# Filler matrix products on the tensor engine in the layer-0 edge loop

A Trainium2 kernel in raw Bass, reviewed for correctness before it was run.

## The reference

~~~python
import numpy as np
import jax
import jax.numpy as jnp
def _softmax(x, axis=-1):
    return jax.nn.softmax(x, axis=axis)
def _gelu(x):
    return jax.nn.gelu(x, approximate=True)
def _silu(x):
    return jax.nn.silu(x)
def _sigmoid(x):
    return jax.nn.sigmoid(x)
def _layernorm(x, axis=-1, eps=1e-05):
    m = jnp.mean(x, axis=axis, keepdims=True)
    v = jnp.var(x, axis=axis, keepdims=True)
    return (x - m) / jnp.sqrt(v + eps)
def _scatter_add(tgt, idx, src, axis=0):
    return tgt.at[idx].add(src)
def _segment_sum(src, seg, n):
    return jax.ops.segment_sum(src, seg, n)
kernel_name = 'mk_gnn_resnorm_d2_gnn_r8_ac1039'
def setup_inputs(seed: int=0):
    np.random.seed(seed)
    _w = jnp.asarray
    def _rec_inputs():
        import jax
        import jax.numpy as jnp
        _gk = jax.random.key(seed)
        x = -0.0009044 + 1 * jax.random.normal(jax.random.fold_in(_gk, 1), (12500, 32), jnp.float32)
        src = jax.random.randint(jax.random.fold_in(_gk, 2), (400000,), 0, 12500, jnp.int32)
        dst = jax.random.randint(jax.random.fold_in(_gk, 3), (400000,), 0, 12500, jnp.int32)
        _o = jnp.argsort(dst, stable=True)
        src = src[_o]
        dst = dst[_o]
        edge_attr_32 = -9.77346e-05 + 0.999888 * jax.random.normal(jax.random.fold_in(_gk, 12), (400000, 32), jnp.float32)
        return (x, src, dst, edge_attr_32)
    x, src, dst, edge_attr_32 = _rec_inputs()
    def _L0_gnn_setup():
        import jax, jax.numpy as jnp
        import numpy as np
        N_NODES = 6250
        N_EDGES = 200000
        D_FEAT = 32
        key = jax.random.key(seed)
        k1, k2, k3, k4 = jax.random.split(key, 4)
        node_feat = jax.random.normal(k1, (N_NODES, D_FEAT), dtype=jnp.float32)
        edge_feat = jax.random.normal(k2, (N_EDGES, D_FEAT), dtype=jnp.float32)
        eps = jnp.zeros((1,), dtype=jnp.float32)
        src = jax.random.randint(k3, (N_EDGES,), 0, N_NODES, dtype=jnp.int64)
        dst = jax.random.randint(k4, (N_EDGES,), 0, N_NODES, dtype=jnp.int64)
        return {'node_feat': node_feat, 'edge_feat': edge_feat, 'eps': eps, 'src': src, 'dst': dst}
    _L0_gnn_all = _L0_gnn_setup()
    _L0_gnn_in = {k: v for k, v in _L0_gnn_all.items() if k in ('eps',)}
    del _L0_gnn_all
    def _L1_gnn_setup():
        import jax, jax.numpy as jnp
        import numpy as np
        N_NODES = 12500
        key = jax.random.key(seed)
        k1, k2, k3 = jax.random.split(key, 3)
        node_f = jax.random.normal(k1, (N_NODES, 32), dtype=jnp.float32)
        src = jax.random.randint(k2, (200000,), 0, N_NODES, dtype=jnp.int64)
        dst = jax.random.randint(k3, (200000,), 0, N_NODES, dtype=jnp.int64)
        return {'node_f': node_f, 'src': src, 'dst': dst}
    _L1_gnn_all = _L1_gnn_setup()
    _L1_gnn_in = {k: v for k, v in _L1_gnn_all.items() if k in ()}
    del _L1_gnn_all
    return {'x': x, 'src': src, 'dst': dst, 'edge_attr_32': edge_attr_32, 'L0_gnn_eps': _L0_gnn_in['eps']}
def reference(x, src, dst, edge_attr_32, L0_gnn_eps):
    import jax
    import jax.numpy as jnp
    def _L0_gnn_ref(node_feat, edge_feat, eps, src, dst):
        import jax, jax.numpy as jnp
        import numpy as np
        N_NODES = 6250
        N_EDGES = 200000
        D_FEAT = 32
        m = jax.nn.relu(node_feat[src] + edge_feat)
        neigh = jax.ops.segment_sum(m, dst, num_segments=node_feat.shape[0])
        return (1.0 + eps[0]) * node_feat + neigh
    def _L1_gnn_ref(node_f, src, dst):
        import jax, jax.numpy as jnp
        import numpy as np
        N_NODES = 12500
        n = node_f.shape[0]
        ones = jnp.ones(src.shape[0], dtype=node_f.dtype)
        out_deg = jnp.clip(jax.ops.segment_sum(ones, src, num_segments=n), 1.0)
        in_deg = jnp.clip(jax.ops.segment_sum(ones, dst, num_segments=n), 1.0)
        x = node_f * jax.lax.rsqrt(out_deg)[:, None]
        agg = jax.ops.segment_sum(x[src], dst, num_segments=n)
        return agg * jax.lax.rsqrt(in_deg)[:, None]
    x = _layernorm(x + _L0_gnn_ref(x, edge_attr_32, L0_gnn_eps, src, dst), axis=-1)
    x = _layernorm(x + _L1_gnn_ref(x, src, dst), axis=-1)
    return x
_drawn_inputs = setup_inputs
def setup_inputs(seed=0):
    import zlib
    import numpy as np
    out = dict(_drawn_inputs(seed))
    spreads = {}
    factors = {}
    for name, (base, spread) in spreads.items():
        noise = np.random.default_rng([zlib.crc32(name.encode()), seed]).standard_normal(out[name].shape)
        drawn = base * np.exp(spread * noise) if base else spread * noise
        out[name] = jnp.asarray(drawn.astype(out[name].dtype))
    for name, factor in factors.items():
        out[name] = (out[name] * factor).astype(out[name].dtype)
    return out
~~~

## The kernel before

This version passed the check below.

Parts that the change does not touch are left out, as marked.

~~~python
import concourse.bass as bass
from concourse import mybir
from contextlib import ExitStack
F32, BF16, F16, I32, U32 = mybir.dt.float32, mybir.dt.bfloat16, mybir.dt.float16, mybir.dt.int32, mybir.dt.uint32
ALU = mybir.AluOpType
ACT = mybir.ActivationFunctionType
AX = mybir.AxisListType
P = 128
PARTS = 3
SPAN = 5
LN_EPS = 1e-5
ROUND = 12582912.0
def build(nc, x, src, dst, edge, eps, out, table, x1):
    N, D = x.shape
    E = src.shape[0]
    J = 25
    GE = P * J
    G = E // GE
    W = P
    X = 32
    L = X - 1
    WD = 108
    Y = 512 - WD
    YQ = Y // 4
    C = -(-N // P)
    DE = D + 1
    D3 = PARTS * D
    TAIL = N - (P - 1) * C
    JA = 13
    R = X + D3
    BANDS = [(0, P - 16), (P - 16, P - 1)]
    NC = G
    TP = 100
    JT = GE // TP
    KEYS = C * SPAN
    CH = 8
    CC, CS = C // 2, CH * SPAN
    HB = JT // CH - 1
    BT, LT = HB * CH, CH
    BP, CP, LP = BT // 2, CH // 2, LT // 2
    HT = [JT // 2, JT - JT // 2]
    HS = [n * SPAN for n in HT]
# ... lines 43 to 47 left out
    stash = [nc.dram_tensor(f"stash{k}", ((NC + 1) // 2, P, HB, 2, CC * CS), BF16, kind="Internal").ap() for k in range(2)]
    degree_d = nc.dram_tensor("degree_d", (L * Y,), F32, kind="Internal").ap()
    with ExitStack() as ctx:
        def allocators(stack):
            return (lambda name, shape, dt=F32: stack.enter_context(nc.sbuf_tensor(name, shape, dt)),
                    lambda name: stack.enter_context(nc.psum_tensor(name, [P, 512], F32)))
        sb, pb = allocators(ctx)
        def sem(name):
            return ctx.enter_context(nc.semaphore(name))
# ... lines 57 to 60 left out
        low = sb("low", [P, 2])
        ident = sb("ident", [P, P])
        fold = sb("fold", [D3, D])
        fold_r = sb("fold_r", [R, DE])
        ones = sb("ones", [P, 1])
        ones_row = sb("ones_row", [1, P])
        iota_bank = pb("iota_ps")
        row_words = iota_bank[:, 0:KEYS // 2]
        iota_ps = row_words.bitcast(F16)
        eps_t = sb("eps_t", [P, 1])
# ... lines 71 to 103 left out
        V, A, PE = Tally(s_v), Tally(s_a), Tally(s_pe)
# ... lines 105 to 136 left out
        with nc.Block() as block:
# ... lines 138 to 143 left out
            def _(ve):
# ... lines 145 to 159 left out
                n = V(ve.tensor_scalar(high[:, :], high[:, :], ROUND, ROUND, ALU.add, ALU.subtract))
                V(ve.tensor_scalar(ident[:, :], iota[:, :], col[:, 0:1], None, ALU.is_equal))
                ve.wait_ge(s_v, n)
                for q, m in enumerate((D, SPAN)):
# ... lines 164 to 173 left out
        def layer_0():
# ... lines 175 to 196 left out
            with ExitStack() as own:
# ... lines 198 to 230 left out
                built = [own.enter_context(nc.psum_tensor(f"built{k}", [P, 2, 512], F32)) for k in range(2)]
# ... lines 232 to 255 left out
                IN = 64
                TB = 512 // NC
                ROUNDS = [(what, t, min(TB, JT - t)) for what in range(2) for t in range(0, JT, TB)]
                HALVES = [(0, JA), (JA, J)]
# ... lines 260 to 294 left out
                def prepare_pe(te):
                    te.wait_ge(s_v, n_first)
                    PE(te.transpose(misc[0:JT, 0:NC], c_first[:, :], ident[0:NC, 0:NC]))
                    te.wait_ge(s_v, n_keys)
                    for k, (what, t, m) in enumerate(ROUNDS):
                        if k >= 2:
                            te.wait_ge(s_a, k - 1)
                        for q in range(m):
                            turned = (c_hi, c_key)[what][:, t + q, :]
                            last = te.transpose(turn[k % 2][0:TP, q * NC:(q + 1) * NC], turned, ident[0:NC, 0:NC])
                        PE(last)
                    te.wait_ge(s_v, n_base)
                    PE(te.matmul(spread[:, 0:G], ones_row[:, :], first[0:1, :], start=True, stop=True))
                    te.wait_ge(s_v, n_bad)
                    for h in range(2):
                        te.matmul(misc[0:HS[h], h * NC:(h + 1) * NC], pick[:, h, 0:HS[h]], first[:, :], start=True, stop=True)
                    PE(te.matmul(misc[0:1, 2 * NC:2 * NC + 1], bad[:, :], ones[0:NC, :], start=True, stop=True))
                def part(n, h):
                    j0, j1 = HALVES[h]
# ... lines 314 to 316 left out
                with nc.Block() as block:
# ... lines 318 to 363 left out
                                                        s_lo[:, j0:j1, 0:1].to_broadcast([P, j1 - j0, L]), ALU.is_equal)
                            if isinstance(g, int) and g == 0:
                                ve.wait_ge(s_a, len(ROUNDS))
                                ve.wait_ge(s_v, n_ready)
                                tables(0, 0)
                                chunk(0, 0, 0)
                            def sums_out():
                                ve.wait_ge(z_agg, g - 1)
                                ve.tensor_tensor(degree[:, :], degree[:, :], agg_degree, ALU.add)
                                ve.tensor_copy(taken[:, :], agg).then_inc(z_taken, 1)
                            if isinstance(g, int) and g == G:
                                ve.wait_ge(z_part2[1], g - 1)
                                indices()
                                sums_out()
                                ve.wait_ge(z_idx[3], g)
                                dst_hot(0)
                                hi_hot(0)
                                hi_hot(1)
                                dst_hot(1)
                                lo_hot(1)
                                add(0)
                                left(0)
                                for k in range(2):
                                    ve.wait_ge(z_stash[k], (NC + 1 - k) // 2 * 16)
                                ve.memset(x_0[P - 32:P, TAIL:C, :], 0.0).then_inc(z_clear, 1)
                                last_part(0)
                                lo_hot(0).then_inc(z_hot, 1)
                                add(1)
                                left(1)
                                last_part(1)
                            else:
                                if sends(g):
                                    add(0)
                                if builds(g):
                                    chunk(g, k, 1)
                                if sends(g):
                                    left(0)
                                    indices()
                                if adds(g):
                                    sums_out()
                                if builds(g):
                                    chunk(g, k, 2)
                                if sends(g):
                                    last_part(0)
                                    ve.wait_ge(z_idx[3], g)
                                    dst_hot(0)
                                    add(1)
                                    hi_hot(0)
                                    left(1)
                                    lo_hot(0).then_inc(z_hot, 1)
                                    hi_hot(1)
                                    lo_hot(1)
                                    dst_hot(1)
                                    last_part(1)
                            if adds(g):
                                base = ve.value_load(first_i[0:1, bass.ds(g - 2, 1)], min_val=0, max_val=N - 1)
                                ve.wait_ge(z_folded, g - 1)
                                window = acc[:, bass.ds(base, WD)]
                                ve.tensor_tensor(window, window, folded, ALU.add)
                                ve.tensor_reduce(counted[D:DE, bass.ds(g - 2, 1)], folded[D:DE, :], AX.X, ALU.add).then_inc(z_acc, 1)
                            if not isinstance(g, int) or g + 1 < G:
                                tables(g + 1, 1 - k)
                                chunk(g + 1, 1 - k, 0)
                        turns(ve, step)
                        ve.wait_ge(z_acc, G)
                        n = V(ve.tensor_reduce(count[D:DE, :], counted[D:DE, :], AX.X, ALU.add))
                        ve.wait_ge(s_v, n)
                        V(ve.tensor_scalar(lost[D:DE, :], count[D:DE, :], float(E), None, ALU.not_equal))
                    @block.sync
                    def _(sp):
                        def load_ids(g, slot, n, s):
                            for p0, p1 in [(0, P - 1), (P - 1, P)]:
                                for ids, ids_d in ((src, src_t), (dst, dst_t)):
                                    sp.dma_start(ids_d[p0:p1, slot:slot + n, :],
                                                 ids[bass.ds(g * GE, n * GE)].rearrange("(k p j) -> p k j", k=n, j=J)[p0:p1]).then_inc(s, 16)
                        def load_edge(g, slot, n, s_e):
                            sp.dma_start(edge_t[:, slot:slot + n, :, :].rearrange("p k j d -> p k (j d)"),
                                         edge[bass.ds(g * GE, n * GE), :].rearrange("(k p j) d -> p k (j d)", k=n, j=J)).then_inc(s_e, 16)
                        load_ids(0, 0, 1, z_in0)
                        sp.dma_start(c_dst.rearrange("g j p -> g (j p)"), dst.rearrange("(g e) -> g e", e=GE)).then_inc(s_prep[0], 16)
                        sp.dma_start(c_src.rearrange("g j p -> g (j p)"), src.rearrange("(g e) -> g e", e=GE)).then_inc(s_prep[1], 16)
                        load_ids(1, 1, 1, z_in[0])
                        load_edge(0, 0, 1, z_edge0)
                        load_edge(1, 1, 1, z_edge[0])
                        load_ids(2, 2, 2, z_in[1])
                        load_edge(2, 2, 2, z_edge[1])
                        sp.dma_start(eps_t[:, :], eps.unsqueeze(0).to_broadcast([P, 1])).then_inc(s_x, 16)
                        def step(g, slot, u):
                            if slot % 2 == 0 and (not isinstance(g, int) or 2 <= g < G - 2):
                                sp.wait_ge(z_copy[1], g)
                                sp.sem_inc(s_mark, 1)
                                sp.wait_ge(z_idx[3], g)
                                n = 1 if isinstance(g, int) and g + 3 == G else 2
                                load_ids(g + 2, (slot + 2) % 4, n, z_in[1 - slot // 2])
                                load_edge(g + 2, (slot + 2) % 4, n, z_edge[1 - slot // 2])
                            if builds(g):
                                sp.wait_ge(z_counts[BP - 1], g + 1)
                                sp.dma_start(stash[slot % 2][bass.ds(u * 2 + slot // 2, 1), :, :, :, :].squeeze(0).rearrange("p q h x -> p (q h x)"),
                                             stage[:, slot % 2, :, :, :].rearrange("p q c d -> p (q c d)")).then_inc(z_stash[slot % 2], 16)
                        turns(sp, step)
                        for k in range(2):
                            sp.wait_ge(z_stash[k], (NC + 1 - k) // 2 * 16)
                        sp.wait_ge(z_clear, 1)
                        for p0, p1 in BANDS:
                            sp.dma_start(x_0[p0:p1, :, :].rearrange("p c d -> p (c d)"),
                                         x[p0 * C:p1 * C, :].rearrange("(p c) d -> p (c d)", c=C)).then_inc(s_x, 16)
                        sp.dma_start(x_0[P - 1:P, 0:TAIL, :].rearrange("p c d -> p (c d)"),
                                     x[(P - 1) * C:N, :].rearrange("(p c) d -> p (c d)", p=1)).then_inc(s_x, 16)
                    @block.gpsimd
                    def _(gp):
                        for h in range(2):
                            gp.iota(pick_i[:, h, :], [[1, max(HT)], [0, SPAN]], base=h * HT[0], channel_multiplier=0).then_inc(s_const, 1)
                        def step(g, slot, u):
                            if builds(g):
                                loaded(gp, z_in, z_in0, slot, u + 1, IN)
                                gp.sem_inc(s_mark, 1)
                                if not isinstance(g, int) or g >= 4:
                                    gp.wait_ge(z_sum[1], g - 3)
                                    gp.sem_inc(s_mark, 1)
                                if not isinstance(g, int) or g >= 5:
                                    gp.wait_ge(z_agg, g - 1)
                                    gp.sem_inc(s_mark, 1)
                                gathers(gp, 0, J, x[:, :], rows[:, slot, :, :], src_t[:, slot, :], z_rows[slot])
                        turns(gp, step)
                    @block.scalar
                    def _(sc):
                        for k, (what, t, m) in enumerate(ROUNDS):
                            sc.wait_ge(s_pe, k + 2)
                            A(sc.activation(hk_all[:, what, t:t + m, :],
                                            turn[k % 2][0:TP, 0:m * NC].rearrange("p (t g) -> p t g", g=NC), ACT.Copy))
                        def step(g, slot, u):
                            prev = (slot + 3) % 4
                            def copy(h):
                                j0, j1 = HALVES[h]
                                if h == 0:
                                    loaded(sc, z_edge, z_edge0, prev, loads(slot, u), 16)
                                if h == 1 or adds(g):
                                    sc.wait_ge(z_part2[1 - h], g - 1 + h)
                                sc.activation(half(h), edge_t[:, prev, j0:j1, :], ACT.Copy).then_inc(z_copy[h], 1)
                            def first_part(h):
                                sc.wait_ge(z_sum[h], g)
                                if h == 0 and adds(g):
                                    sc.wait_ge(z_agg, g - 1)
                                sc.activation(part(0, h), half(h), ACT.Relu).then_inc(z_part0[h], 1)
                            def second_part(h):
                                sc.wait_ge(z_left[h], g)
                                sc.activation(part(1, h), half(h), ACT.Copy).then_inc(z_part1[h], 1)
                            def evict(n0, n1):
                                if not builds(g):
                                    return
                                for n in range(n0, n1):
                                    q, d0 = n // CP, n % CP * 2 * SPAN
                                    if n == 0 and not (isinstance(g, int) and g < 2):
                                        sc.wait_ge(z_stash[slot % 2], (u * 2 + slot // 2) * 16)
                                    sc.wait_ge(z_built[n], g + 1)
                                    sc.activation(stage[:, slot % 2, q, :, d0:d0 + 2 * SPAN].rearrange("p c (b d) -> p b c d", b=2),
                                                  built[n % 2][:, :, 0:KEYS].rearrange("p b (c d) -> p b c d", d=SPAN), ACT.Copy).then_inc(z_counts[n], 1)
                            if sends(g):
                                copy(0)
                            evict(0, 1)
                            if sends(g):
                                first_part(0)
                            evict(1, 2)
                            if sends(g):
                                second_part(0)
                            evict(2, 5)
                            if sends(g):
                                copy(1)
                            evict(5, 6)
                            if sends(g):
                                first_part(1)
                            evict(6, 7)
                            if sends(g):
                                second_part(1)
                            evict(7, BP)
                        turns(sc, step)
                    @block.tensor
                    def _(te):
                        te.wait_ge(s_v, n_const)
                        prepare_pe(te)
                        def step(g, slot, u):
                            def fold_sums():
                                if adds(g):
                                    te.wait_ge(z_taken, g - 1)
                                    te.matmul(folded, fold_r[:, :], taken[:, :], start=True, stop=True).then_inc(z_folded, 1)
                            def sum_up(j0, j1):
                                if not sends(g):
                                    return
                                for j in range(j0, j1):
                                    if j == 0:
                                        te.wait_ge(z_hot, g)
                                    if j == JA:
                                        te.wait_ge(z_part2[1], g)
                                    last = te.matmul(agg_bank[:, :], msg[:, j, :], hot[:, j, :], start=(j == 0), stop=(j == J - 1))
                                if j1 == J:
                                    last.then_inc(z_agg, 1)
                            if not builds(g):
                                fold_sums()
                                sum_up(0, J)
                                return
                            for n in range(BP):
                                if n == 2 * CP:
                                    fold_sums()
                                r = (slot * HB + n // CP) % 2
                                if n % CP == 0:
                                    te.wait_ge(z_chunk[n // CP], g + 1)
                                if n >= 2:
                                    te.wait_ge(z_counts[n - 2], g + 1)
                                elif not (isinstance(g, int) and g == 0):
                                    te.wait_ge(z_counts[BP + n - 2], g)
                                for b in range(2):
                                    t = n % CP * 2 + b
                                    last = te.matmul(built[n % 2][:, b, 0:KEYS], b_hot[:, r, t, :], key_hot[:, r, t, :], start=True, stop=True)
                                last.then_inc(z_built[n], 1)
                                if n >= BP - 3:
                                    sum_up((n - BP + 3) * 3, (n - BP + 4) * 3)
                            sum_up(9, J)
                        turns(te, step)
                general_sums(0, x[:, :], J, DE, (src_t, dst_t, rows, quot, hot[:, :, 0:W], agg_bank[:, 0:W]), edge_t, msg[:, :, X:R], msg[:, :, 0:1])
        n_first = n_keys = n_base = n_bad = n_ready = 0
        def layer_1():
            LAST = NC + 1
            pairs = NC // 2 - 1
            def each(engine, step, last):
                step(1, 1, 0)
                with engine.Fori(0, pairs) as i:
                    for slot in range(2):
                        step(i * 2 + (2 + slot), slot, i + 1)
                for k in range(2 + 2 * pairs, last + 1):
                    step(k, k % 2, k // 2)
            def within(k, lo, hi):
                return not isinstance(k, int) or lo <= k <= hi
            with ExitStack() as own:
                sb, pb = allocators(own)
                src_t = sb("src_1", [P, 1, J1], I32)
                dst_t = sb("dst_1", [P, 1, J1], I32)
                rows = sb("rows_1", [P, 1, J1, D3], BF16)
                rel = sb("rel_1", [P, J1])
                dst_hot = sb("dst_hot_1", [P, J1, W], BF16)
                hk_g = sb("hk_g1", [TP, 2, 2, LT, 2], F16)
                hi_hot = sb("hi_hot_1", [TP, 2, LT, P], BF16)
                key_hot = big[0:TP, 2 * C * D:2 * C * D + LT * KEYS].bitcast(BF16).rearrange("p (s t m) -> p s t m", s=2, t=LT)
                prod = sb("prod", [D3, JT * SPAN])
                slots = sb("slots", [HS[0], 2, PARTS, D], BF16)
                slot_left = sb("slot_left", [HS[0], 2, D])
                place_hot = sb("place_hot", [HS[0], 2, WD], BF16)
                built = [own.enter_context(nc.psum_tensor(f"built_1{k}", [P, 2, 512], F32)) for k in range(2)]
                sums = [pb(f"applied{k}") for k in range(2)]
                applied = [bank[0:D3, 0:JT * SPAN] for bank in sums]
                agg = sums[0][A1:A1 + D, 0:W]
                small = pb("small")
                slot_ps = small[0:HS[0], 0:2 * D].rearrange("s (h d) -> s h d", d=D)
                put = small[A1:A1 + D, 2 * D:2 * D + WD]
                l_keys = sem("l_keys")
                l_chunk = sem("l_chunk")
                l_part = sem("l_part")
                l_place = sem("l_place")
                l_moved = sem("l_moved")
                l_root = sem("l_root")
                l_rin = sem("l_rin")
                l_built = sem("l_built")
                l_half = sem("l_half")
                l_slot = sem("l_slot")
                l_put = sem("l_put")
                l_counts = sem("l_counts")
                l_prod = sem("l_prod")
                y = x_0
                sq = big[:, C * D:2 * C * D].rearrange("p (c d) -> p c d", d=D)
                stat = sb("stat0", [P, C])
                var = sb("var0", [P, C])
                scale = sb("scale0", [P, C])
                turn = [sums[0], sums[1], small]
                degree_ps = built[1][:, 1, :]
                degree_t = sb("degree_t", [YQ, 4, X])
                f_turn = sem("f_turn")
                f_used = sem("f_used")
                f_eps = sem("f_eps")
                f_count = sem("f_count")
                f_turned = sem("f_turned")
                f_degree_d = sem("f_degree_d")
                f_degree = sem("f_degree")
                f_root = sem("f_root")
                f_stat = sem("f_stat")
                f_centred = sem("f_centred")
                f_squares = sem("f_squares")
                f_var = sem("f_var")
                f_dev = sem("f_dev")
                f_scale = sem("f_scale")
                f_left = sem("f_left")
                f_part = sem("f_part")
                f_table = sem("f_table")
                def part_of(h, n):
                    c0, c1 = PART[h]
                    return x_parts[:, c0:c1, n * D:(n + 1) * D]
                def build_first(te, n):
                    if n >= 2:
                        te.wait_ge(l_counts, n - 1)
                    for b in range(2):
                        t = 2 * n + b
                        last = te.matmul(built[n % 2][:, b, 0:KEYS], hi_hot[:, 0, t, :], key_hot[:, 0, t, :], start=True, stop=True)
                    last.then_inc(l_built, 1)
                def copy_first(sc, n):
                    d0 = n * 2 * SPAN
                    sc.wait_ge(l_built, n + 1)
                    sc.activation(counts[:, 0, HB, :, d0:d0 + 2 * SPAN].rearrange("p c (b d) -> p b c d", b=2),
                                  built[n % 2][:, :, 0:KEYS].rearrange("p b (c d) -> p b c d", d=SPAN), ACT.Copy).then_inc(l_counts, 1)
                def normalize_pe(te):
                    for q in range(4):
                        last = te.transpose(degree_ps[0:YQ, q * X:(q + 1) * X], degree[:, q * YQ:(q + 1) * YQ], ident[0:X, 0:X])
                    last.then_inc(f_count, 1)
                    for k, (c0, n) in enumerate(FR):
                        if k >= 3:
                            te.wait_ge(f_used, k - 2)
                        for t in range(n):
                            last = te.transpose(turn[k % 3][:, t * DE:(t + 1) * DE], acc[:, c0 + t:c0 + t + (P - 1) * C + 1:C], ident[0:DE, 0:DE])
                        last.then_inc(f_turn, 1)
                        if 3 <= k < 3 + LP:
                            if k == 3:
                                te.wait_ge(l_chunk, 1)
                                te.wait_ge(f_turned, 2)
                            build_first(te, k - 3)
                    te.wait_ge(f_used, len(FR))
                def normalize_dve(ve, chunk):
                    def sums(k):
                        c0, n = FR[k]
                        bank = turn[k % 3][:, 0:n * DE].rearrange("p (t m) -> p t m", m=DE)
                        ve.wait_ge(f_turn, k + 1)
                        ve.scalar_tensor_tensor(y[:, c0:c0 + n, :], x_0[:, c0:c0 + n, :], eps_t[:, 0:1], bank[:, :, 0:D], ALU.mult, ALU.add)
                        ve.tensor_scalar(r_in[:, c0:c0 + n], bank[:, :, D], 1.0, None, ALU.max).then_inc(f_used, 1)
                    def mean(h):
                        c0, c1 = PART[h]
                        ve.wait_ge(f_used, (CUT, len(FR))[h])
                        ve.tensor_reduce(stat[:, c0:c1], y[:, c0:c1, :], AX.X, ALU.add).then_inc(f_stat, 1)
                        ve.wait_ge(f_stat, 2 * h + 1)
                        ve.tensor_scalar(stat[:, c0:c1], stat[:, c0:c1], 1.0 / D, None, ALU.mult).then_inc(f_stat, 1)
                    def centred(h):
                        c0, c1 = PART[h]
                        ve.wait_ge(f_stat, 2 * h + 2)
                        ve.tensor_tensor(y[:, c0:c1, :], y[:, c0:c1, :], wide(stat, c0, c1), ALU.subtract).then_inc(f_centred, 1)
                    def variance(h):
                        c0, c1 = PART[h]
                        ve.wait_ge(f_squares, h + 1)
                        ve.tensor_reduce(var[:, c0:c1], sq[:, c0:c1, :], AX.X, ALU.add).then_inc(f_var, 1)
                    def scaled(h):
                        c0, c1 = PART[h]
                        ve.wait_ge(f_dev, h + 1)
                        ve.reciprocal(rstd[:, c0:c1], rstd[:, c0:c1]).then_inc(f_scale, 1)
                        ve.wait_ge(f_scale, 2 * h + 2)
                        ve.tensor_tensor(scale[:, c0:c1], rstd[:, c0:c1], r_out[:, c0:c1], ALU.mult).then_inc(f_scale, 1)
                        ve.wait_ge(f_scale, 2 * h + 3)
                        ve.tensor_tensor(sq[:, c0:c1, :], y[:, c0:c1, :], wide(scale, c0, c1), ALU.mult).then_inc(f_left, 1)
                    def left(h, after_left, after_part):
                        c0, c1 = PART[h]
                        ve.wait_ge(f_left, after_left)
                        ve.wait_ge(f_part, after_part)
                        ve.tensor_tensor(sq[:, c0:c1, :], sq[:, c0:c1, :], part_of(h, 0), ALU.subtract).then_inc(f_left, 1)
                    def last_part(h, after_left, after_part):
                        c0, c1 = PART[h]
                        ve.wait_ge(f_left, after_left)
                        ve.wait_ge(f_part, after_part)
                        ve.tensor_tensor(part_of(h, 2), sq[:, c0:c1, :], part_of(h, 1), ALU.subtract).then_inc(f_table, 1)
                    ve.memset(r_out[:, :], 1.0).then_inc(f_turned, 1)
                    chunk(0, 0)
                    ve.wait_ge(f_count, 1)
                    ve.tensor_copy(degree_t[:, :, :], degree_ps[0:YQ, 0:4 * X].rearrange("p (q m) -> p q m", m=X)).then_inc(f_turned, 1)
                    ve.wait_ge(s_x, 64)
                    ve.tensor_scalar(eps_t[:, :], eps_t[:, :], 2.0, None, ALU.add).then_inc(f_eps, 1)
                    ve.wait_ge(f_eps, 1)
                    for k in range(CUT):
                        sums(k)
                    mean(0)
                    sums(CUT)
                    centred(0)
                    ve.wait_ge(f_degree_d, 48)
                    ve.tensor_scalar(r_out[:, :], r_out[:, :], 1.0, None, ALU.max).then_inc(f_degree, 1)
                    for k in range(CUT + 1, len(FR)):
                        sums(k)
                    mean(1)
                    variance(0)
                    ve.wait_ge(f_root, 1)
                    ve.reciprocal(r_out[:, :], r_out[:, :]).then_inc(f_scale, 1)
                    centred(1)
                    scaled(0)
                    variance(1)
                    left(0, 1, 1)
                    scaled(1)
                    last_part(0, 2, 2)
                    left(1, 3, 3)
                    chunk(1, 1)
                    last_part(1, 4, 4)
                def normalize_act(sc):
                    def squares(h):
                        c0, c1 = PART[h]
                        sc.wait_ge(f_centred, h + 1)
                        sc.activation(sq[:, c0:c1, :], y[:, c0:c1, :], ACT.Square).then_inc(f_squares, 1)
# ... lines 759 to 793 left out
                with nc.Block() as block:
# ... lines 795 to 859 left out
                    def _(te):
                        def step(k, slot, use):
# ... lines 862 to 865 left out
                            def build(n):
# ... lines 867 to 872 left out
                                for b in range(2):
                                    t = 2 * n + b
                                    last = te.matmul(built[n % 2][:, b, 0:KEYS], hi_hot[:, slot, t, :], key_hot[:, slot, t, :], start=True, stop=True)
                                last.then_inc(l_built, 1)
                            def apply(c0, c1):
# ... lines 878 to 892 left out
                            def fold_slots():
# ... lines 894 to 897 left out
                                for h in range(2):
                                    last = te.matmul(slot_ps[:, h, :], prod[:, h * HS[0]:h * HS[0] + HS[h]],
                                                     fold[:, :], start=True, stop=True)
                                last.then_inc(l_slot, 1)
                            def put_slots():
# ... lines 903 to 922 left out
        def general_sums(layer, nodes, n, M, buffers, edge_t, msg, one):
# ... lines 924 to 929 left out
            B = 4 if layer == 0 else 1
            IN = 48 if layer == 0 else 32
            VT = B + 3 * C
# ... lines 933 to 1005 left out
        TC = 14
        FR = [(c, min(TC, C - c)) for c in range(0, C, TC)]
        CUT = 4
        PART = [(0, CUT * TC), (CUT * TC, C)]
        def wide(ap, c0, c1):
            return ap[:, c0:c1].unsqueeze(2).to_broadcast([P, c1 - c0, D])
        def finish_1():
            with ExitStack() as own:
# ... lines 1014 to 1027 left out
                with nc.Block() as block:
                    @block.tensor
                    def _(te):
                        for k, (c0, n) in enumerate(FR):
                            if k >= 4:
                                te.wait_ge(h_used, k - 3)
                            for t in range(n):
                                last = te.transpose(turn[k % 4][:, t * D:(t + 1) * D], acc_1[:, c0 + t:c0 + t + (P - 1) * C + 1:C], ident[A1:A1 + D, A1:A1 + D])
                            last.then_inc(h_turn, 1)
                    @block.vector
# ... lines 1038 to 1096 left out
        with ExitStack() as later:
            with nc.psum_tensor("fold_bank", [P, 512], F32) as fold_bank:
                layer_0()
            counts = later.enter_context(nc.sbuf_tensor("counts", [P, 2, HB + 1, C, CS], BF16))
            layer_1()
        finish_1()
_INS = ['x', 'src', 'dst', 'edge_attr_32', 'L0_gnn_eps']
def kernel(**inputs):
# ... lines 1105 to 1110 left out
    for name in _INS:
        a = _np.ascontiguousarray(inputs[name])
        arrays[f"in_{name}"] = a
        args.append(nc.dram_tensor(f"in_{name}", a.shape, _mybir.dt.from_np(a.dtype), kind="ExternalInput").ap())
    n, d = inputs['x'].shape
    out = nc.dram_tensor("out", (n, d), _mybir.dt.float32, kind="ExternalOutput").ap()
    padded = -(-n // P) * P
    table = nc.dram_tensor("table", (padded, PARTS * d), _mybir.dt.bfloat16, kind="Internal").ap()
    x1 = nc.dram_tensor("x1", (padded, d), _mybir.dt.float32, kind="Internal").ap()
# ... lines 1120 to 1123 left out
~~~

## The change

The tensor engine waits often in layer 0, between the count products and the message sums, and its clock falls back when it idles. The change issues short runs of bf16 products after each pair of count matmuls and after each finished message sum, to keep the array active. They read the constant identity, reinterpreted as bf16, and write the upper half of the bank that holds the iota row. That half holds none of the row and nothing reads the products, so results should not change.

~~~diff
--- before.py
+++ after.py
@@ -540,8 +540,12 @@
                     @block.tensor
                     def _(te):
                         te.wait_ge(s_v, n_const)
                         prepare_pe(te)
+                        spare = ident[:, :].bitcast(BF16)
+                        def idle_products(n):
+                            for _ in range(n):
+                                te.matmul(iota_bank[:, 256:512], spare[:, 0:P], spare[:, :], start=True, stop=True)
                         def step(g, slot, u):
                             def fold_sums():
                                 if adds(g):
                                     te.wait_ge(z_taken, g - 1)
@@ -556,8 +560,9 @@
                                         te.wait_ge(z_part2[1], g)
                                     last = te.matmul(agg_bank[:, :], msg[:, j, :], hot[:, j, :], start=(j == 0), stop=(j == J - 1))
                                 if j1 == J:
                                     last.then_inc(z_agg, 1)
+                                    idle_products(2)
                             if not builds(g):
                                 fold_sums()
                                 sum_up(0, J)
                                 return
@@ -574,8 +579,9 @@
                                 for b in range(2):
                                     t = n % CP * 2 + b
                                     last = te.matmul(built[n % 2][:, b, 0:KEYS], b_hot[:, r, t, :], key_hot[:, r, t, :], start=True, stop=True)
                                 last.then_inc(z_built[n], 1)
+                                idle_products(2)
                                 if n >= BP - 3:
                                     sum_up((n - BP + 3) * 3, (n - BP + 4) * 3)
                             sum_up(9, J)
                         turns(te, step)
~~~

## The check

The check is the build for the chip, then a run in the instruction-level simulator with its race detector on. The run must end, and the outputs must be finite and agree with the reference within bounds. The ways it can end:

A. it passes
B. a data race: two accesses to the same memory (SBUF, PSUM or DRAM) that nothing orders, a PSUM bank conflict among them
C. a semaphore race: a wait that different increments can meet, or an increment or clear that is not ordered with a wait and can change what the wait sees
D. deadlock or hang: instructions wait on each other for ever, whether the build finds the cycle, the simulator stops, or the run times out
E. NaN or inf turns up in an output or on the way
F. wrong values: finite, but they differ from the reference by more than the check allows
G. a read of memory that was never written or still holds another tile's data, or an access out of bounds
H. the build refuses the kernel: no space, an operand or instruction that the hardware rules do not allow, or a check of the builder such as low-precision accumulation
I. the chip stops the program with an error

## The review, before the run

**New accesses.** `idle_products` reads `spare`, which is `ident` seen as bf16, and writes `iota_bank[:, 256:512]`. No wait and no increment is attached. A building step adds 12 × 2 products after `last.then_inc(z_built[n], 1)`, and a step that completes a message sum adds two more.

**Operands: safe.**
- `ident` is [128, 128] F32, so the view is [128, 256] bf16. The stationary slice is 128 wide, the moving operand 256 and the output 256 F32 columns. That fits one bank.
- An F32 1.0 splits into bf16 0.0 and 1.0, so no NaN pattern appears.
- `te.wait_ge(s_v, n_const)` precedes the products, and `prepare_pe` already uses `ident` under the same wait.

**Bytes in the iota bank: disjoint.** N = 12500 gives C = 98 and KEYS = 490. `row_words = iota_bank[:, 0:KEYS // 2]` therefore covers words 0 to 244, and the products start at word 256. `start=True` clears written-bits over the whole bank but leaves data alone, so the iota values survive. Values should stay right.

**Bank ordering: not safe.** This is the place to trust least.
- `iota_ps` is the F16 view of the same bank. Its 490 entries match the key axis of `key_hot`, and its dtype matches the keys. The body of `chunk` is elided, but VectorE almost certainly compares against `iota_ps` there to build `key_hot`.
- Until now the tensor engine has no visible access to this bank during the edge loop, so those reads need no ordering against it.
- The products write all 128 partitions, so all four quadrants. VectorE's reads for TP = 100 partitions start in quadrant 0 and reach quadrant 3. No quadrant separates them.
- The Trainium skill's "PSUM — Partial Sum Buffer" page says that two engines on one bank and quadrant collide even at disjoint columns, and that the guard must be by bank and quadrant.

**Is there an edge by accident?** Take step g.
- The tensor engine passes `te.wait_ge(z_chunk[n // CP], g + 1)` for n = 0 once chunk 0 is ready. With CP = 4 it then issues count matmuls n = 0 to 3, each followed by two fillers.
- VectorE goes on to `chunk(g, k, 1)`. The hot tables have two slots, `r = (slot * HB + n // CP) % 2`, so that chunk need only wait for an earlier slot to be released. It need not wait for current matmuls 0 to 3.
- Chunk 1's iota reads and the fillers of chunk 0's matmuls are therefore unordered. The same holds for `chunk(g, k, 2)` and `chunk(g + 1, 1 - k, 0)` against later fillers.
- `z_built[n]` is attached to the count matmul in front of the fillers, so it never certifies their completion. No filler waits for VectorE to leave the bank.

The overlap recurs across the G = 125 groups. It is the normal double-buffered schedule, not a corner case.

**Other PSUM state.**
- Fillers fall inside the open `agg_bank` accumulation (j = 0 to 8, during n = 9 to 11), but in another bank. Their `start=True` cannot clear that group's bits.
- `built[n % 2]` keeps its handshake through `z_built` and `z_counts`.
- Fillers overwrite one another on one in-order engine, and nothing reads them.

**Semaphores and progress.** All existing increments stay on the same matmuls: `z_built[n]` once per building step, `z_agg` on j = J − 1, `z_folded` unchanged. No wait was added, so no cycle can form. The fillers lengthen PE time but are finite.

**Build.** No allocation is added. Slicing a bitcast view is already done for `big`, and PSUM output is F32.

**Remaining doubt.** The body of `chunk` is hidden, and a detector that compares only bytes would let this through. Giving the iota row a bank of its own fits a kernel that respects the bank rule.

Chances: A 14%, B 79%, C 1%, D 1%, E 1%, F 1%, G 1%, H 1%, I 1%.

Forecast: B

## The result

The version failed with a data race.

~~~text
PsumBankConflict: PSUM bank conflict (core 0): PE WRITE(iota_ps) and the earlier DVE READ(iota_ps) both use PSUM bank 0, partitions 0-31, and nothing orders them: the earlier instruction is DVE instruction #45 and engine PE is only synchronized with DVE instructions through #43. Two engines may not access one 2048-byte PSUM bank within the same 32-partition quadrant at the same time, reads included and whether or not their bytes overlap (here partitions 0-99 on DVE and 0-127 on PE): the bank is one single-ported RAM per partition and the hardware does not arbitrate. On trn2 the NEFF runs to completion and NRT reports TRAINIUM_NC_ERROR_TYPE_PSUM_COLLISION (NRT_EXEC_COMPLETED_WITH_ERR, code 1004), a colliding read can return corrupted data and a colliding Activation or DVE write is mostly dropped; measured for every pairing of a PE write, an Activation read or write and a DVE read or write in one block, clean across quadrants and across banks. Order the two with a semaphore wait, or put them on different banks. (neuron-cc's scheduler fences such pairs, in a pass concourse does not run; Tile serializes the accesses to each PSUM bank.)
Prior Instruction I-142 : DVE TensorTensor out=[dt.bfloat16@x_parts_set+3920:[[9408, 100], [1, 3920]]] in=[dt.float16@iota_ps_set:[[1024, 100], [0, 8], [1, 490]], dt.float16@hk_g_set+64:[[192, 100], [2, 8], [0, 245], [1, 2]]] op=AluOpType.is_equal  update:S[z_chunk1]++1
Current Instruction I-2869 :  PE Matmult out=[dt.float32@iota_ps_set+256:[[512, 128], [1, 256]]] in=[dt.bfloat16@ident_set:[[256, 128], [1, 256]], dt.bfloat16@ident_set:[[256, 128], [1, 128]]] start_tensor_calc=True stop_tensor_calc=True tile_size=(128, 128) tile_position=(0, 0) 
~~~

## The repair

A later version passed the same check. Against the failing version:

~~~diff
--- before.py
+++ after.py
@@ -538,19 +538,19 @@
                             evict(7, BP)
                         turns(sc, step)
                     @block.tensor
                     def _(te):
                         te.wait_ge(s_v, n_const)
                         prepare_pe(te)
                         spare = ident[:, :].bitcast(BF16)
                         def idle_products(n):
                             for _ in range(n):
-                                te.matmul(iota_bank[:, 256:512], spare[:, 0:P], spare[:, :], start=True, stop=True)
+                                te.matmul(fold_bank[A1:P, 0:256], spare[:, 0:P - A1], spare[:, :], start=True, stop=True)
                         def step(g, slot, u):
                             def fold_sums():
                                 if adds(g):
                                     te.wait_ge(z_taken, g - 1)
                                     te.matmul(folded, fold_r[:, :], taken[:, :], start=True, stop=True).then_inc(z_folded, 1)
                             def sum_up(j0, j1):
                                 if not sends(g):
                                     return
                                 for j in range(j0, j1):
~~~

## Why

**The cause.** The added line is `te.matmul(iota_bank[:, 256:512], spare[:, 0:P], spare[:, :], start=True, stop=True)`. It makes the tensor engine write the bank that holds the iota row. The message shows VectorE reading that row in the edge loop to build one-hot keys. The change adds no wait in front of the products and no increment on them.

**Bytes do not overlap, banks do.** The read is 490 F16 values, words 0 to 244 of the bank. The write is words 256 to 511. Both lie in one 2048-byte bank. The read covers partitions 0-99 and the write 0-127, so all four quadrants are shared. The message names the first, "PSUM bank 0, partitions 0-31".

**The order of events.**
- The prior instruction is a VectorE `is_equal` between `iota_ps` and the keys, and it carries `update:S[z_chunk1]++1`. It is the key comparison of chunk 1. Its output offset of 3920 is 8 × 490, the second place in the two-place key table.
- The tensor engine first learns of that instruction through `te.wait_ge(z_chunk[n // CP], g + 1)` at n = 4, since CP is 4.
- For n = 0 to 3 it has waited, of that step's chunks, only for chunk 0, and after each of these count pairs `idle_products(2)` now runs.
- The message fits: the read is DVE #45 and PE is synchronized through #43. That #43 belongs to chunk 0 is an inference, because the body of `chunk` is left out.

Before the change this gap was harmless. In the reported step the count matmuls of n = 0 to 3 write `built` and read the first place of the tables, while chunk 1's key comparison reads the iota row and `hk_g` and writes the second place. The filler is what made chunk 1's iota read a conflicting access.

**The repair.** One line changes. The output becomes `fold_bank[A1:P, 0:256]` and the stationary slice narrows to `spare[:, 0:P - A1]` to match the number of output partitions. The destination does the work: no filler touches the iota bank any more, so VectorE's key reads again share no bank with them. The narrower stationary slice only keeps the shapes consistent. The places and number of the fillers, the operand `spare` and every semaphore are as in the failing version.

This is a cure and not a silencing. It adds no ordering, but it removes the shared bank and quadrant, which is exactly what the rule is about.

The new start partition `A1` matters as well. VectorE reads `folded`, which has DE = 33 rows. If it lives in `fold_bank` from partition 0, as the name and the slice `folded[D:DE, :]` suggest, it lies in partitions 0 to 32, and fillers from a start at 64 or 96 would stay in other quadrants. The skill's PSUM page also says that a `first_mm` write clears written-bits only in the quadrants it writes, so `folded` would keep its state.

**Not settled.** The definitions of `A1` and `folded` are left out, so the quadrant argument rests on the repaired version having passed. The message names one pair. The same lines suggest that the iota reads of other chunks race too, but no run shows it. Whether the fillers keep the array's clock up is not shown.

## On a chip

Yes, it could do harm: the Trainium skill's "PSUM — Partial Sum Buffer" page gives measured runs in which a TensorE write overlapping a VectorE read in one bank and quadrant raises `PSUM_COLLISION`, even at disjoint columns, and the colliding reads mostly get wrong data. Here the damaged read would be the iota row in a key comparison, so counts could be wrong while the run ends with status 1004. Whether the two overlap in time on a given run was not measured for this kernel.

## The review in hindsight

The review forecast B and named the mechanism. Two steps decided it. First, it did not stop at "Bytes in the iota bank: disjoint" but went on to the bank and quadrant rule. Second, it looked for an accidental edge and found none: "Chunk 1's iota reads and the fillers of chunk 0's matmuls are therefore unordered." The message names that pair, a read that increments `z_chunk1` against a filler. Reading `z_built[n]` as attached to the count matmul in front of the fillers was also right.

One small inexactness had no effect. The review places the fillers inside the open `agg_bank` group "during n = 9 to 11". The fillers that follow n = 9 come before `sum_up(0, 3)`, so they precede j = 0; only those after n = 10 and n = 11 lie inside the open group. The bank is a different one either way.

The doubt about "a detector that compares only bytes" is answered by the message, which says bytes need not overlap.

## What to carry to other kernels

Before sending scratch output to the unused part of a PSUM bank, list every engine that still reads or writes that bank, constants included, and compare by bank and 32-partition quadrant rather than by bytes. A semaphore increment on the instruction in front of added work says nothing about the added work, and a wait for one chunk orders nothing against the next chunk that another engine is already building. Look for a place where no other engine touches the same bank and quadrant, and check that no live data and no open accumulation group of the tensor engine itself lies there. If the bank and quadrant must be shared, check the order in both directions: the added write after the earlier accesses, and the later accesses after the added write.
